# Re-division of SBUF between the layer-0 rotated operand buffer and the Vector product ring

A Trainium2 kernel in raw Bass, reviewed for correctness before it was run.

## The reference

~~~python
import numpy as np
import jax
import jax.numpy as jnp
def _softmax(x, axis=-1):
    return jax.nn.softmax(x, axis=axis)
def _gelu(x):
    return jax.nn.gelu(x, approximate=True)
def _silu(x):
    return jax.nn.silu(x)
def _sigmoid(x):
    return jax.nn.sigmoid(x)
def _layernorm(x, axis=-1, eps=1e-05):
    m = jnp.mean(x, axis=axis, keepdims=True)
    v = jnp.var(x, axis=axis, keepdims=True)
    return (x - m) / jnp.sqrt(v + eps)
def _scatter_add(tgt, idx, src, axis=0):
    return tgt.at[idx].add(src)
def _segment_sum(src, seg, n):
    return jax.ops.segment_sum(src, seg, n)
kernel_name = 'mk_dlrm_tower_d1_rec_r8_1f33e9'
def setup_inputs(seed: int=0):
    np.random.seed(seed)
    _w = jnp.asarray
    def _rec_inputs():
        import jax
        import jax.numpy as jnp
        _tk = jax.random.key(seed)
        dense_ctx = jax.random.normal(jax.random.fold_in(_tk, 190), (512, 16), jnp.float32)
        ids = jnp.stack([jax.random.randint(jax.random.fold_in(_tk, 200 + f), (512,), 0, v, jnp.int32) for f, v in enumerate([1250, 1250, 1250, 125000, 1000, 125000, 1000, 1000, 1250, 1000, 1000, 125000, 12500, 125000, 1000, 1000, 12500, 1250, 1250, 1250, 1000, 12500, 12500, 1250, 125000, 12500, 125000, 1250, 1250, 12500, 1250, 1250])], axis=1)
        tbl_0 = 0.05 * jax.random.normal(jax.random.fold_in(_tk, 500 + 0), (1250, 16), jnp.float32)
        tbl_1 = 0.05 * jax.random.normal(jax.random.fold_in(_tk, 500 + 1), (1250, 16), jnp.float32)
        tbl_2 = 0.05 * jax.random.normal(jax.random.fold_in(_tk, 500 + 2), (1250, 16), jnp.float32)
        tbl_3 = 0.05 * jax.random.normal(jax.random.fold_in(_tk, 500 + 3), (125000, 16), jnp.float32)
        tbl_4 = 0.05 * jax.random.normal(jax.random.fold_in(_tk, 500 + 4), (1000, 16), jnp.float32)
        tbl_5 = 0.05 * jax.random.normal(jax.random.fold_in(_tk, 500 + 5), (125000, 16), jnp.float32)
        tbl_6 = 0.05 * jax.random.normal(jax.random.fold_in(_tk, 500 + 6), (1000, 16), jnp.float32)
        tbl_7 = 0.05 * jax.random.normal(jax.random.fold_in(_tk, 500 + 7), (1000, 16), jnp.float32)
        tbl_8 = 0.05 * jax.random.normal(jax.random.fold_in(_tk, 500 + 8), (1250, 16), jnp.float32)
        tbl_9 = 0.05 * jax.random.normal(jax.random.fold_in(_tk, 500 + 9), (1000, 16), jnp.float32)
        tbl_10 = 0.05 * jax.random.normal(jax.random.fold_in(_tk, 500 + 10), (1000, 16), jnp.float32)
        tbl_11 = 0.05 * jax.random.normal(jax.random.fold_in(_tk, 500 + 11), (125000, 16), jnp.float32)
        tbl_12 = 0.05 * jax.random.normal(jax.random.fold_in(_tk, 500 + 12), (12500, 16), jnp.float32)
        tbl_13 = 0.05 * jax.random.normal(jax.random.fold_in(_tk, 500 + 13), (125000, 16), jnp.float32)
        tbl_14 = 0.05 * jax.random.normal(jax.random.fold_in(_tk, 500 + 14), (1000, 16), jnp.float32)
        tbl_15 = 0.05 * jax.random.normal(jax.random.fold_in(_tk, 500 + 15), (1000, 16), jnp.float32)
        tbl_16 = 0.05 * jax.random.normal(jax.random.fold_in(_tk, 500 + 16), (12500, 16), jnp.float32)
        tbl_17 = 0.05 * jax.random.normal(jax.random.fold_in(_tk, 500 + 17), (1250, 16), jnp.float32)
        tbl_18 = 0.05 * jax.random.normal(jax.random.fold_in(_tk, 500 + 18), (1250, 16), jnp.float32)
        tbl_19 = 0.05 * jax.random.normal(jax.random.fold_in(_tk, 500 + 19), (1250, 16), jnp.float32)
        tbl_20 = 0.05 * jax.random.normal(jax.random.fold_in(_tk, 500 + 20), (1000, 16), jnp.float32)
        tbl_21 = 0.05 * jax.random.normal(jax.random.fold_in(_tk, 500 + 21), (12500, 16), jnp.float32)
        tbl_22 = 0.05 * jax.random.normal(jax.random.fold_in(_tk, 500 + 22), (12500, 16), jnp.float32)
        tbl_23 = 0.05 * jax.random.normal(jax.random.fold_in(_tk, 500 + 23), (1250, 16), jnp.float32)
        tbl_24 = 0.05 * jax.random.normal(jax.random.fold_in(_tk, 500 + 24), (125000, 16), jnp.float32)
        tbl_25 = 0.05 * jax.random.normal(jax.random.fold_in(_tk, 500 + 25), (12500, 16), jnp.float32)
        tbl_26 = 0.05 * jax.random.normal(jax.random.fold_in(_tk, 500 + 26), (125000, 16), jnp.float32)
        tbl_27 = 0.05 * jax.random.normal(jax.random.fold_in(_tk, 500 + 27), (1250, 16), jnp.float32)
        tbl_28 = 0.05 * jax.random.normal(jax.random.fold_in(_tk, 500 + 28), (1250, 16), jnp.float32)
        tbl_29 = 0.05 * jax.random.normal(jax.random.fold_in(_tk, 500 + 29), (12500, 16), jnp.float32)
        tbl_30 = 0.05 * jax.random.normal(jax.random.fold_in(_tk, 500 + 30), (1250, 16), jnp.float32)
        tbl_31 = 0.05 * jax.random.normal(jax.random.fold_in(_tk, 500 + 31), (1250, 16), jnp.float32)
        _rk = jax.random.fold_in(_tk, 7)
        W_top1 = 0.0693375 * jax.random.normal(jax.random.fold_in(_tk, 801), (208, 512), jnp.float32)
        W_top2 = 0.0441942 * jax.random.normal(jax.random.fold_in(_tk, 802), (512, 256), jnp.float32)
        W_top3 = 0.0625 * jax.random.normal(jax.random.fold_in(_tk, 803), (256, 1), jnp.float32)
        b_top1 = jnp.zeros((512,), jnp.float32)
        b_top2 = jnp.zeros((256,), jnp.float32)
        return (dense_ctx, ids, tbl_0, tbl_1, tbl_2, tbl_3, tbl_4, tbl_5, tbl_6, tbl_7, tbl_8, tbl_9, tbl_10, tbl_11, tbl_12, tbl_13, tbl_14, tbl_15, tbl_16, tbl_17, tbl_18, tbl_19, tbl_20, tbl_21, tbl_22, tbl_23, tbl_24, tbl_25, tbl_26, tbl_27, tbl_28, tbl_29, tbl_30, tbl_31, W_top1, b_top1, W_top2, b_top2, W_top3)
    dense_ctx, ids, tbl_0, tbl_1, tbl_2, tbl_3, tbl_4, tbl_5, tbl_6, tbl_7, tbl_8, tbl_9, tbl_10, tbl_11, tbl_12, tbl_13, tbl_14, tbl_15, tbl_16, tbl_17, tbl_18, tbl_19, tbl_20, tbl_21, tbl_22, tbl_23, tbl_24, tbl_25, tbl_26, tbl_27, tbl_28, tbl_29, tbl_30, tbl_31, W_top1, b_top1, W_top2, b_top2, W_top3 = _rec_inputs()
    def _L0_rec_setup():
        import jax, jax.numpy as jnp
        import numpy as np
        B, M, D = (2048, 32, 16)
        LAYERS = [64, 64, 64]
        key = jax.random.key(seed)
        ks = jax.random.split(key, 4)
        inp = {'embeddings': jax.random.normal(ks[0], (B, M, D), dtype=jnp.float32)}
        hk_1 = M
        for i, hk in enumerate(LAYERS):
            scale = (2.0 / (M * hk_1 + hk)) ** 0.5
            inp[f'W{i}'] = jax.random.normal(ks[i + 1], (M, hk_1, hk), dtype=jnp.float32) * scale
            hk_1 = hk
        return inp
    _L0_rec_all = _L0_rec_setup()
    _L0_rec_in = {k: v for k, v in _L0_rec_all.items() if k in ('W0', 'W1', 'W2')}
    del _L0_rec_all
    return {'dense_ctx': dense_ctx, 'ids': ids, 'tbl_0': tbl_0, 'tbl_1': tbl_1, 'tbl_2': tbl_2, 'tbl_3': tbl_3, 'tbl_4': tbl_4, 'tbl_5': tbl_5, 'tbl_6': tbl_6, 'tbl_7': tbl_7, 'tbl_8': tbl_8, 'tbl_9': tbl_9, 'tbl_10': tbl_10, 'tbl_11': tbl_11, 'tbl_12': tbl_12, 'tbl_13': tbl_13, 'tbl_14': tbl_14, 'tbl_15': tbl_15, 'tbl_16': tbl_16, 'tbl_17': tbl_17, 'tbl_18': tbl_18, 'tbl_19': tbl_19, 'tbl_20': tbl_20, 'tbl_21': tbl_21, 'tbl_22': tbl_22, 'tbl_23': tbl_23, 'tbl_24': tbl_24, 'tbl_25': tbl_25, 'tbl_26': tbl_26, 'tbl_27': tbl_27, 'tbl_28': tbl_28, 'tbl_29': tbl_29, 'tbl_30': tbl_30, 'tbl_31': tbl_31, 'W_top1': W_top1, 'b_top1': b_top1, 'W_top2': W_top2, 'b_top2': b_top2, 'W_top3': W_top3, 'L0_rec_W0': _L0_rec_in['W0'], 'L0_rec_W1': _L0_rec_in['W1'], 'L0_rec_W2': _L0_rec_in['W2']}
def reference(dense_ctx, ids, tbl_0, tbl_1, tbl_2, tbl_3, tbl_4, tbl_5, tbl_6, tbl_7, tbl_8, tbl_9, tbl_10, tbl_11, tbl_12, tbl_13, tbl_14, tbl_15, tbl_16, tbl_17, tbl_18, tbl_19, tbl_20, tbl_21, tbl_22, tbl_23, tbl_24, tbl_25, tbl_26, tbl_27, tbl_28, tbl_29, tbl_30, tbl_31, W_top1, b_top1, W_top2, b_top2, W_top3, L0_rec_W0, L0_rec_W1, L0_rec_W2):
    import jax
    import jax.numpy as jnp
    def _L0_rec_ref(embeddings, W0, W1, W2):
        import jax, jax.numpy as jnp
        import numpy as np
        B, M, D = (2048, 32, 16)
        LAYERS = [64, 64, 64]
        x0 = embeddings
        xk = x0
        outs = []
        for W in (W0, W1, W2):
            xk = jax.nn.relu(jnp.einsum('bmd,bhd,mhk->bkd', x0, xk, W))
            outs.append(jnp.sum(xk, axis=2))
        return jnp.concatenate(outs, axis=1)
    e = jnp.stack([tbl_0[ids[:, 0]], tbl_1[ids[:, 1]], tbl_2[ids[:, 2]], tbl_3[ids[:, 3]], tbl_4[ids[:, 4]], tbl_5[ids[:, 5]], tbl_6[ids[:, 6]], tbl_7[ids[:, 7]], tbl_8[ids[:, 8]], tbl_9[ids[:, 9]], tbl_10[ids[:, 10]], tbl_11[ids[:, 11]], tbl_12[ids[:, 12]], tbl_13[ids[:, 13]], tbl_14[ids[:, 14]], tbl_15[ids[:, 15]], tbl_16[ids[:, 16]], tbl_17[ids[:, 17]], tbl_18[ids[:, 18]], tbl_19[ids[:, 19]], tbl_20[ids[:, 20]], tbl_21[ids[:, 21]], tbl_22[ids[:, 22]], tbl_23[ids[:, 23]], tbl_24[ids[:, 24]], tbl_25[ids[:, 25]], tbl_26[ids[:, 26]], tbl_27[ids[:, 27]], tbl_28[ids[:, 28]], tbl_29[ids[:, 29]], tbl_30[ids[:, 30]], tbl_31[ids[:, 31]]], axis=1)
    z = _L0_rec_ref(e, L0_rec_W0, L0_rec_W1, L0_rec_W2)
    z = z.reshape(z.shape[0], -1)
    h = jnp.concatenate([z, dense_ctx], axis=1)
    h = jnp.maximum(h @ W_top1 + b_top1, 0.0)
    h = jnp.maximum(h @ W_top2 + b_top2, 0.0)
    y = h @ W_top3
    return y
_drawn_inputs = setup_inputs
def setup_inputs(seed=0):
    import zlib
    import numpy as np
    out = dict(_drawn_inputs(seed))
    spreads = {'b_top1': (0.0, 2.0), 'b_top2': (0.0, 0.8)}
    factors = {'tbl_0': 8.0,
     'tbl_1': 8.0,
     'tbl_2': 8.0,
     'tbl_3': 8.0,
     'tbl_4': 8.0,
     'tbl_5': 8.0,
     'tbl_6': 8.0,
     'tbl_7': 8.0,
     'tbl_8': 8.0,
     'tbl_9': 8.0,
     'tbl_10': 8.0,
     'tbl_11': 8.0,
     'tbl_12': 8.0,
     'tbl_13': 8.0,
     'tbl_14': 8.0,
     'tbl_15': 8.0,
     'tbl_16': 8.0,
     'tbl_17': 8.0,
     'tbl_18': 8.0,
     'tbl_19': 8.0,
     'tbl_20': 8.0,
     'tbl_21': 8.0,
     'tbl_22': 8.0,
     'tbl_23': 8.0,
     'tbl_24': 8.0,
     'tbl_25': 8.0,
     'tbl_26': 8.0,
     'tbl_27': 8.0,
     'tbl_28': 8.0,
     'tbl_29': 8.0,
     'tbl_30': 8.0,
     'tbl_31': 8.0,
     'L0_rec_W0': 3.779,
     'L0_rec_W1': 8.0,
     'L0_rec_W2': 8.0,
     'dense_ctx': 8.0}
    for name, (base, spread) in spreads.items():
        noise = np.random.default_rng([zlib.crc32(name.encode()), seed]).standard_normal(out[name].shape)
        drawn = base * np.exp(spread * noise) if base else spread * noise
        out[name] = jnp.asarray(drawn.astype(out[name].dtype))
    for name, factor in factors.items():
        out[name] = (out[name] * factor).astype(out[name].dtype)
    return out
~~~

## The kernel before

This version passed the check below.

~~~python
from contextlib import ExitStack
import concourse.bass as bass
from concourse import mybir
F32 = mybir.dt.float32
I32 = mybir.dt.int32
ALU = mybir.AluOpType
ACT = mybir.ActivationFunctionType
AX_X = mybir.AxisListType.X
P = 128
BATCH, FIELDS, DIM, HID = 512, 32, 16, 64
CHUNK = 32
N = CHUNK * DIM
PAIR = 2 * N
PAIRS = BATCH // (2 * CHUNK)
STREAMS = 2
MREP = 4
HROWS = P // MREP
TILES = FIELDS // MREP
HHALF = HID // HROWS
L0TILES = FIELDS // 2 // MREP
QUART = 4
GATHERS = 2 * CHUNK // QUART
F_TOP1, F_TOP2 = 512, 256
BLOCKS = [(0, 0, N, 0, GATHERS // 2), (0, N, N, GATHERS // 2, GATHERS // 2)]
BLOCKS += [(pair, 0, PAIR, 0, GATHERS) for pair in range(1, PAIRS)]
LAST = len(BLOCKS) - 1
def stream(b):
    return BLOCKS[b][0] % STREAMS
def turn(b):
    return sum(1 for a in range(b) if stream(a) == stream(b))
BEGUN = [(0, 0), (1, 0), (0, 1), (1, 1), (2, 0), (0, 2), (1, 2), (2, 1),
         (0, 3), (2, 2), (0, 4), (1, 3), (1, 4), (2, 3),
         (0, 5), (2, 4), (0, 6), (1, 5), (1, 6), (2, 5),
         (0, 7), (2, 6), (0, 8), (1, 7), (1, 8), (2, 7), (2, 8)]
INSIDE = {(0, 1): 4, (0, 2): 2}
SPREAD = [(1, 0), (1, 1), (2, 0), (1, 2), (2, 1), (2, 2)]
POOL_TILES = {(1, 0): 0, (1, 1): 2, (2, 0): 1, (2, 1): 3, (1, 2): 3, (2, 2): 3, (1, 3): 3, (1, 4): 3,
              (2, 3): 3, (2, 4): 3, (1, 5): 3, (1, 6): 4, (2, 5): 4, (2, 6): 5, (1, 7): 4, (1, 8): 5,
              (2, 7): 5, (2, 8): 3}
FIRST_GATHERS = 2 * GATHERS
GATHERS_IN = {(1, 1): (8, 2), (2, 0): (5,), (1, 2): (8, 0, 4), (2, 1): (2, 2, 1), (0, 3): (2,),
              (2, 2): (3, 0, 2), (0, 4): (1,), (1, 3): (10, 0, 0), (1, 4): (7, 0, 0), (2, 3): (2, 2, 3),
              (0, 5): (2,), (2, 4): (2, 1, 2), (0, 6): (1,), (1, 5): (9, 0, 0), (1, 6): (7, 0, 0, 0),
              (2, 5): (3, 2, 3, 0)}
SPLIT = {8: (3, 3, 2), 7: (3, 2, 2), 6: (3, 3), 5: (3, 2), 4: (2, 2), 3: (3,), 2: (2,)}
SPLIT_LAST = (2, 2, 1)
VTILES = 9
PRING = 4
FRING = 3
RRING = 3
GRING = 4
IN_FLIGHT = 3
FIELDS_ORDER = [0, 1, 6, 2, 3, 7, 4, 5]
def vector_units(step):
    layer, b = step
    if layer == 0:
        if b < 2:
            return [(0, 0, 1), (0, 1, 1), (0, 2, 2), (0, L0TILES, 1)]
        return [(0, 0, L0TILES)]
    units = [(0, t, 2) for t in range(0, TILES, 2)] if step in ((1, 0), (1, 1)) else [(0, 0, 3), (0, 3, 3), (0, 6, 2)]
    t = 0
    for nt in SPLIT[TILES - POOL_TILES[step]] if step != BEGUN[-1] else SPLIT_LAST:
        units.append((1, t, nt))
        t += nt
    assert t == TILES - POOL_TILES[step]
    return units
def pool_units(step):
    layer, b = step
    if layer == 0:
        return [(0, L0TILES)] if b > 1 else []
    return [(1, t) for t in range(TILES - POOL_TILES[step], TILES)]
def tensor_units(step):
    v, p = len(vector_units(step)), len(pool_units(step))
    if step[0] == 0:
        return [("v", u) for u in range(v)] + [("p", u) for u in range(p)]
    order, done, tiles = [], 0, 0
    for u in range(v):
        order.append(("v", u))
        tiles += vector_units(step)[u][2]
        while done < p and tiles >= 3 + 2.5 * done and u < v - 1:
            order.append(("p", done))
            done += 1
        if u == v - 2:
            order += [("p", m) for m in range(done, p)]
    return order
def vector_program():
    program = []
    for step in BEGUN:
        mine = [(step, u) for u in range(len(vector_units(step)))]
        if step in INSIDE:
            at = next(i for i, (outer, u) in enumerate(program)
                      if outer == BEGUN[BEGUN.index(step) - 1] and u == INSIDE[step])
            program[at:at] = mine
        else:
            program += mine
    return program
def tensor_program():
    program = []
    for step in BEGUN:
        mine = [(step, who, u) for who, u in tensor_units(step)]
        if step in INSIDE:
            at = program.index((BEGUN[BEGUN.index(step) - 1], "v", INSIDE[step]))
            program[at:at] = mine
        else:
            program += mine
    for step in SPREAD:
        for g in range(HHALF):
            made = VECTOR[spread_after(step, g) - 1]
            at = program.index((made[0], "v", made[1])) + 1
            while program[at][1] == "spread":
                at += 1
            program.insert(at, (step, "spread", g))
    return program
VECTOR = vector_program()
def vectors_to(step):
    return max(i for i, (of, _) in enumerate(VECTOR) if of == step) + 1
def source(step):
    return step[0] - 1, step[1]
FACTORS = list(dict.fromkeys((step, vector_units(step)[u][0]) for step, u in VECTOR))
FACTOR_USED = [max(i for i, (step, u) in enumerate(VECTOR) if (step, vector_units(step)[u][0]) == entry) + 1
               for entry in FACTORS]
def factor_free(entry):
    e = FACTORS.index(entry)
    return FACTOR_USED[e - FRING] if e >= FRING else 0
def spread_after(step, g):
    return max(factor_free((step, g)), min(vectors_to(source(step)) + 1, VECTOR.index((step, 0))))
TENSOR = tensor_program()
ORDER = sorted(BEGUN, key=lambda step: max(i for i, (of, who, u) in enumerate(TENSOR) if of == step))
POOLS = [(step, u) for step in BEGUN for u in range(len(pool_units(step)))]
POOLS_USED = [(step, u) for step, who, u in TENSOR if who == "p"]
assert VECTOR == [(step, u) for step, who, u in TENSOR if who == "v"]
assert sorted(POOLS) == sorted(POOLS_USED)
def pools_to(step):
    return max([i + 1 for i, (of, _) in enumerate(POOLS) if of == step], default=0)
def pools_used_to(step):
    return max([i + 1 for i, (of, _) in enumerate(POOLS_USED) if of == step], default=0)
SPREADS = [(step, g) for step, who, g in TENSOR if who == "spread"]
COPIED = [step for step in BEGUN if step in SPREAD and pool_units(step)]
def places():
    at, out = 0, []
    for step, u in VECTOR:
        nt = vector_units(step)[u][2]
        if at + nt > VTILES:
            at = 0
        over = [j for j, (first, tiles, _) in enumerate(out) if first < at + nt and at < first + tiles]
        out.append((at, nt, over[-1] + 1 if over else 0))
        at += nt
    return out
PLACES = places()
PLANE = [entry for entry in POOLS if entry[0][0]]
PRODUCT_USED = [POOLS_USED.index(entry) + 1 for entry in PLANE]
COLUMNS = [0]
for _step, _u in VECTOR:
    COLUMNS.append(COLUMNS[-1] + vector_units(_step)[_u][2] * BLOCKS[_step[1]][2])
def sum_places():
    places, due = {}, list(ORDER)
    for i in range(len(VECTOR)):
        while due and vectors_to(due[0]) <= i + 1 and COLUMNS[i + 1] - COLUMNS[vectors_to(due[0])] >= 6 * PAIR:
            places.setdefault(i, []).append(due.pop(0))
    return places, due
SUMS_AFTER, SUMS_LAST = sum_places()
RELU_LAG, SPREAD_LAG, RELAY_LAG, OWN_LEAD = PAIR, PAIR, 9 * PAIR, 2 * PAIR
def scalar_program():
    due = []
    for step in BEGUN:
        due.append((COLUMNS[vectors_to(step)] + RELU_LAG, "relu", step, 0))
        for g in range(HHALF if step[0] else 1):
            free = COLUMNS[factor_free((step, g))]
            if step in SPREAD:
                if step in COPIED and g == 1:
                    due.append((COLUMNS[spread_after(step, g)] + SPREAD_LAG, "copy", step, g))
            elif step[0]:
                due.append((max(free, COLUMNS[vectors_to(source(step))] + RELAY_LAG), "put", step, g))
            else:
                first = COLUMNS[VECTOR.index((step, 0))]
                due.append((max(free, first - OWN_LEAD), "put", step, g))
    return [work for _, *work in sorted(due, key=lambda item: item[0])]
SCALAR = scalar_program()
PUT = [(step, g) for what, step, g in SCALAR if what == "put"]
assert [step for what, step, g in SCALAR if what == "relu"] == ORDER
assert [step for what, step, g in SCALAR if what == "copy"] == COPIED
def cin_dlrm(nc, table, ids, first_row, unit, w0a, w0b, w0c, w1, w2, wt1, bt1, wt2, bt2, wt3, dense, out):
    with ExitStack() as ctx:
        def sb(name, shape, dt=F32):
            return ctx.enter_context(nc.sbuf_tensor(name, shape, dt))
        def ps(name, shape):
            return ctx.enter_context(nc.psum_tensor(name, shape, F32))
        def sem(name):
            return ctx.enter_context(nc.semaphore(name))
        fields_dram = [nc.dram_tensor(f"fields{b}", (2 * FIELDS, block[2]), F32).ap()
                       for b, block in enumerate(BLOCKS)]
        ids_sb = sb("ids_sb", [P, PAIRS * GATHERS], I32)
        first_sb = sb("first_sb", [P, 1], I32)
        index = sb("index", [P, PAIRS * GATHERS], I32)
        gathered = sb("gathered", [P, GRING, GATHERS, DIM])
        own = [sb(f"own{s}", [P, PAIR]) for s in range(STREAMS)]
        rotated = [sb(f"rotated{s}", [P, L0TILES, PAIR]) for s in range(STREAMS)]
        opposite = [sb(f"opposite{s}", [P, 2, PAIR // QUART]) for s in range(STREAMS)]
        fields = [sb(f"fields_sb{s}", [P, TILES, PAIR]) for s in range(STREAMS)]
        hidden = [sb(f"hidden{s}", [P, HHALF, PAIR]) for s in range(STREAMS)]
        relu_out = [sb(f"relu_out{n}", [P, N]) for n in range(RRING)]
        vz = sb("vz", [P, VTILES, PAIR])
        pz = sb("pz", [P, PRING, PAIR])
        oz = sb("oz", [P, PAIR // QUART])
        unit_sb = sb("unit_sb", [P, P])
        w0a_sb = sb("w0a_sb", [P, L0TILES * HID])
        w0b_sb = sb("w0b_sb", [P, L0TILES * HID])
        w0c_sb = sb("w0c_sb", [P, MREP, HID])
        w_sb = [sb("w0_sb", [P, L0TILES, HID]),
                sb("w1_sb", [P, HHALF * TILES, HID]), sb("w2_sb", [P, HHALF * TILES, HID])]
        feats = [sb(f"feats{layer}", [P, PAIRS, CHUNK]) for layer in range(3)]
        wt3_sb = sb("wt3_sb", [P, F_TOP2 // P])
        bt1_sb = sb("bt1_sb", [P, F_TOP1 // P])
        bt2_sb = sb("bt2_sb", [P, F_TOP2 // P])
        wt1_sb = rotated[0][:, 0, 0:F_TOP1]
        wt1d_sb = rotated[0][:, 0, F_TOP1:2 * F_TOP1]
        wt2_sb = rotated[0][:, 1, :].rearrange("p (m n) -> p m n", n=F_TOP2)
        stack01 = rotated[0][:, 2, 0:BATCH]
        stack2 = rotated[0][:, 2, BATCH:2 * BATCH]
        top1 = vz[:, 0:2, :].rearrange("p a (m n) -> p (a m) n", n=BATCH)
        top2 = vz[:, 2, :].rearrange("p (m n) -> p m n", n=BATCH)
        y_sb = vz[0:1, 3, 0:BATCH]
        factor = [ps(f"factor{n}", [P, 2, N]) for n in range(FRING)]
        acc = ps("acc", [P, 2, N])
        ids_in = sem("ids_in")
        index_ready = sem("index_ready")
        rows_in = [sem(f"rows_in{b}") for b in range(len(BLOCKS))]
        scratch_in = [[sem(f"scratch_in{s}_{c}") for c in range(2)] for s in range(STREAMS)]
        own_in = [sem(f"own_in{s}") for s in range(STREAMS)]
        rotated_in = [[sem(f"rotated_in{s}_{t}") for t in range(L0TILES)] for s in range(STREAMS)]
        opposite_in = [sem(f"opposite_in{s}") for s in range(STREAMS)]
        fields_in = [[sem(f"fields_in{s}_{t}") for t in range(TILES)] for s in range(STREAMS)]
        w0_in, w0_ready, w1_in, w2_in = sem("w0_in"), sem("w0_ready"), sem("w1_in"), sem("w2_in")
        unit_in = sem("unit_in")
        top_in, stack01_in, stack2_in = sem("top_in"), sem("stack01_in"), sem("stack2_in")
        factor_put, factor_spread, hidden_copied = sem("factor_put"), sem("factor_spread"), sem("hidden_copied")
        vz_ready, vz_used = sem("vz_ready"), sem("vz_used")
        pz_ready, pz_used = sem("pz_ready"), sem("pz_used")
        relu_done, sums_done = sem("relu_done"), sem("sums_done")
        relayed = [[sem(f"relayed{s}_{g}") for g in range(HHALF)] for s in range(STREAMS)]
        top1_ps, top1_done = sem("top1_ps"), sem("top1_done")
        top2_ps, top2_done = sem("top2_ps"), sem("top2_done")
        y_ps, y_done, out_done = sem("y_ps"), sem("y_done"), sem("out_done")
        def factor_of(step, g):
            half = BLOCKS[step[1]][2] // 2
            return factor[FACTORS.index((step, g)) % FRING][:, :, 0:half]
        def acc_of(step, ab):
            return acc[ab * HID:(ab + 1) * HID, ORDER.index(step) % 2, 0:BLOCKS[step[1]][2] // 2]
        def relu_of(step):
            return relu_out[ORDER.index(step) % RRING][:, 0:BLOCKS[step[1]][2] // 2]
        def hidden_of(step, g):
            _, col, cols, _, _ = BLOCKS[step[1]]
            return hidden[stream(step[1])][:, g, col:col + cols]
        def landed(b):
            return 16 * (turn(b) + 1)
        def relay_count(step):
            return 32 * sum(1 for of in BEGUN[:BEGUN.index(step) + 1] if of not in SPREAD and of[0]
                            and stream(of[1]) == stream(step[1]))
        def top1_bank(m):
            return factor[m // 2][:, m % 2, :]
        def top2_bank(m):
            return factor[2][:, m, :]
        block = ctx.enter_context(nc.Block())
        @block.sync
        def _(sp):
            sp.dma_start(ids_sb[:, :], ids).then_inc(ids_in, 16)
            sp.dma_start(first_sb[:, :], first_row).then_inc(ids_in, 16)
            sp.dma_start(w0a_sb[:, :], w0a).then_inc(w0_in, 16)
            sp.dma_start(w0b_sb[:, :], w0b).then_inc(w0_in, 16)
            sp.dma_start(w0c_sb[:, :, :], w0c).then_inc(w0_in, 16)
            sp.dma_start(unit_sb[:, :], unit).then_inc(unit_in, 16)
            sp.dma_start(w_sb[1][:, :, :], w1).then_inc(w1_in, 16)
            sp.dma_start(w_sb[2][:, :, :], w2).then_inc(w2_in, 16)
            sp.dma_start(wt3_sb[:, :], wt3).then_inc(top_in, 16)
            sp.dma_start(bt1_sb[:, :], bt1).then_inc(top_in, 16)
            sp.dma_start(bt2_sb[:, :], bt2).then_inc(top_in, 16)
            def scratch(b):
                pair, _, _, first, rows = BLOCKS[b]
                sp.wait_ge(rows_in[b], 16 * rows)
                for c in range(2):
                    copy = fields_dram[b][c * FIELDS:(c + 1) * FIELDS, :]
                    sp.dma_start(copy.rearrange("m (q x) -> (m q) x", q=QUART),
                                 gathered[:, pair % GRING, first:first + rows, :].rearrange("p b d -> p (b d)")) \
                      .then_inc(scratch_in[stream(b)][c], 16)
            def layer0_operands(b):
                _, col, cols, _, _ = BLOCKS[b]
                span, s = fields_dram[b], stream(b)
                sp.wait_ge(scratch_in[s][0], landed(b))
                if b > 2:
                    before = (0, max(a for a in range(b) if stream(a) == s))
                    sp.wait_ge(vz_ready, vectors_to(before))
                    sp.wait_ge(factor_put, PUT.index((before, 0)) + 1)
                    sp.wait_ge(pz_ready, pools_to(before))
                sp.dma_start(own[s][:, col:col + cols],
                             span[0:FIELDS, None, :].broadcast_to([FIELDS, MREP, cols])).then_inc(own_in[s], 16)
                sp.wait_ge(scratch_in[s][1], landed(b))
                quarter = cols // QUART
                both = bass.AP(span.tensor, span.offset, [[quarter, P], [FIELDS // 2 * cols, 2], [1, quarter]])
                sp.dma_start(opposite[s][:, :, col // QUART:col // QUART + quarter], both) \
                  .then_inc(opposite_in[s], 16)
                sent = [own_in[s], opposite_in[s]]
                for t in range(L0TILES):
                    turned = bass.AP(span.tensor, span.offset + MREP * t * cols,
                                     [[cols, FIELDS], [cols, MREP], [1, cols]])
                    if len(sent) >= IN_FLIGHT:
                        sp.wait_ge(sent[-IN_FLIGHT], landed(b))
                    sp.dma_start(rotated[s][:, t, col:col + cols], turned).then_inc(rotated_in[s][t], 16)
                    sent.append(rotated_in[s][t])
            def field_tiles(b, first=0, end=TILES):
                _, col, cols, _, _ = BLOCKS[b]
                span, s = fields_dram[b], stream(b)
                if b > 2 and first == 0:
                    before = (2, max(a for a in range(b) if stream(a) == s))
                    sp.wait_ge(vz_ready, vectors_to(before))
                    sp.wait_ge(pz_ready, pools_to(before))
                for k in range(first, end):
                    t = FIELDS_ORDER[k]
                    each = bass.AP(span.tensor, span.offset + MREP * t * cols,
                                   [[0, HROWS], [cols, MREP], [1, cols]])
                    if k >= IN_FLIGHT:
                        sp.wait_ge(fields_in[s][FIELDS_ORDER[k - IN_FLIGHT]], landed(b))
                    sp.dma_start(fields[s][:, t, col:col + cols], each).then_inc(fields_in[s][t], 16)
            for b in range(2):
                scratch(b)
                layer0_operands(b)
                field_tiles(b)
            scratch(2)
            layer0_operands(2)
            field_tiles(2)
            for b in range(3, len(BLOCKS), 2):
                scratch(b)
                layer0_operands(b)
                scratch(b + 1)
                layer0_operands(b + 1)
                field_tiles(b)
                field_tiles(b + 1)
            sp.wait_ge(vz_ready, vectors_to((0, LAST - 1)))
            sp.dma_start(wt1_sb, wt1[0:2 * HID, :]).then_inc(top_in, 16)
            sp.dma_start(wt1d_sb[0:HID + DIM, :], wt1[2 * HID:3 * HID + DIM, :]).then_inc(top_in, 16)
            sp.dma_start(stack2[HID:HID + DIM, :], dense).then_inc(top_in, 16)
            sp.dma_start(wt2_sb, wt2.rearrange("(m p) n -> p m n", p=P)).then_inc(top_in, 16)
            half_cols = BATCH // 2
            for layer in range(2):
                sp.wait_ge(sums_done, ORDER.index((layer, LAST)) + 1)
                for ab in range(2):
                    sp.dma_start(stack01[layer * HID:(layer + 1) * HID, ab * half_cols:(ab + 1) * half_cols],
                                 feats[layer][ab * HID:(ab + 1) * HID, :, :].rearrange("p c j -> p (c j)")) \
                      .then_inc(stack01_in, 16)
            sp.wait_ge(sums_done, len(ORDER))
            for ab in range(2):
                sp.dma_start(stack2[0:HID, ab * half_cols:(ab + 1) * half_cols],
                             feats[2][ab * HID:(ab + 1) * HID, :, :].rearrange("p c j -> p (c j)")) \
                  .then_inc(stack2_in, 16)
        @block.gpsimd
        def _(pool):
            def gather(i):
                pair, j = divmod(i, GATHERS)
                b = next(b for b, (of, _, _, first, rows) in enumerate(BLOCKS)
                         if of == pair and first <= j < first + rows)
                if j == 0 and pair >= GRING:
                    before = max(a for a in range(len(BLOCKS)) if BLOCKS[a][0] == pair - GRING)
                    for c in range(2):
                        pool.wait_ge(scratch_in[stream(before)][c], landed(before))
                nc.gpsimd.indirect_dma_start(
                    gathered[:, pair % GRING, j, :], None, table,
                    bass.IndirectOffsetOnAxis(ap=index[:, i:i + 1], axis=0)).then_inc(rows_in[b], 16)
            def opposite_product(step):
                _, col, cols, _, _ = BLOCKS[step[1]]
                s, quarter = stream(step[1]), cols // QUART
                at = slice(col // QUART, col // QUART + quarter)
                pool.wait_ge(opposite_in[s], landed(step[1]))
                if step[1] > 2:
                    pool.wait_ge(pz_used, pools_used_to((0, step[1] - 1)))
                nc.gpsimd.tensor_tensor(oz[:, 0:quarter], opposite[s][:, 0, at], opposite[s][:, 1, at],
                                        ALU.mult).then_inc(pz_ready, 1)
            def product(step, u):
                _, col, cols, _, _ = BLOCKS[step[1]]
                s = stream(step[1])
                g, t = pool_units(step)[u]
                if step[0] == 1:
                    pool.wait_ge(fields_in[s][t], landed(step[1]))
                if u == 0 and step in SPREAD:
                    pool.wait_ge(hidden_copied, COPIED.index(step) + 1)
                elif u == 0:
                    pool.wait_ge(relayed[s][g], relay_count(step))
                at = PLANE.index((step, u))
                if at >= PRING:
                    pool.wait_ge(pz_used, PRODUCT_USED[at - PRING])
                nc.gpsimd.tensor_tensor(pz[:, at % PRING, 0:cols], fields[s][:, t, col:col + cols],
                                        hidden_of(step, g), ALU.mult).then_inc(pz_ready, 1)
            pool.wait_ge(ids_in, 32)
            nc.gpsimd.tensor_tensor(index[:, :], ids_sb[:, :], first_sb[:, :].broadcast_to([P, PAIRS * GATHERS]),
                                    ALU.add).then_inc(index_ready, 1)
            pool.wait_ge(index_ready, 1)
            for i in range(FIRST_GATHERS):
                gather(i)
            sent = FIRST_GATHERS
            for step, u in POOLS:
                if step in GATHERS_IN:
                    for i in range(sent, sent + GATHERS_IN[step][u]):
                        gather(i)
                    sent += GATHERS_IN[step][u]
                if step[0] == 0:
                    opposite_product(step)
                else:
                    product(step, u)
            assert sent == PAIRS * GATHERS, sent
        @block.vector
        def _(dve):
            dve.wait_ge(w0_in, 48)
            nc.vector.tensor_tensor(w_sb[0][:, :, :].rearrange("p t k -> p (t k)"), w0a_sb[:, :], w0b_sb[:, :],
                                    ALU.add).then_inc(w0_ready, 1)
            def product(i):
                step, u = VECTOR[i]
                layer, b = step
                _, col, cols, _, _ = BLOCKS[b]
                s = stream(b)
                g, t, nt = vector_units(step)[u]
                at, _, free = PLACES[i]
                if free:
                    dve.wait_ge(vz_used, free)
                if layer == 0 and t == L0TILES:
                    quarter = cols // QUART
                    part = slice(col // QUART, col // QUART + quarter)
                    dve.wait_ge(opposite_in[s], landed(b))
                    nc.vector.tensor_tensor(vz[:, at, 0:quarter], opposite[s][:, 0, part], opposite[s][:, 1, part],
                                            ALU.mult).then_inc(vz_ready, 1)
                    return
                if step in SPREAD:
                    dve.wait_ge(factor_spread, SPREADS.index((step, g)) + 1)
                    if g == 1 and step in COPIED:
                        dve.wait_ge(hidden_copied, COPIED.index(step) + 1)
                else:
                    dve.wait_ge(factor_put, PUT.index((step, g)) + 1)
                for tile in range(t, t + nt):
                    if layer == 0:
                        dve.wait_ge(rotated_in[s][tile], landed(b))
                    elif layer == 1 and g == 0:
                        dve.wait_ge(fields_in[s][tile], landed(b))
                src = fields[s] if layer else rotated[s]
                half = cols // 2
                nc.vector.tensor_tensor(vz[:, at:at + nt, 0:cols].rearrange("p t (a n) -> p t a n", n=half),
                                        src[:, t:t + nt, col:col + cols].rearrange("p t (a n) -> p t a n", n=half),
                                        factor_of(step, g)[:, None, :, :].broadcast_to([P, nt, 2, half]),
                                        ALU.mult).then_inc(vz_ready, 1)
            def dim_sums(step):
                layer, b = step
                pair, col, cols, _, _ = BLOCKS[b]
                first, count = col // DIM // 2, cols // DIM // 2
                dve.wait_ge(relu_done, ORDER.index(step) + 1)
                nc.vector.tensor_reduce(feats[layer][:, pair, first:first + count],
                                        relu_of(step).rearrange("p (b d) -> p b d", d=DIM),
                                        op=ALU.add, axis=AX_X).then_inc(sums_done, 1)
            for i in range(len(VECTOR)):
                product(i)
                for done in SUMS_AFTER.get(i, []):
                    dim_sums(done)
            for done in SUMS_LAST:
                dim_sums(done)
        @block.scalar
        def _(act):
            def put_factor(step, g):
                _, col, cols, _, _ = BLOCKS[step[1]]
                s = stream(step[1])
                if factor_free((step, g)):
                    act.wait_ge(vz_ready, factor_free((step, g)))
                if step[0] == 0:
                    act.wait_ge(own_in[s], landed(step[1]))
                    src = own[s][:, col:col + cols]
                else:
                    act.wait_ge(relayed[s][g], relay_count(step))
                    src = hidden_of(step, g)
                nc.scalar.activation(factor_of(step, g), src.rearrange("p (a n) -> p a n", a=2),
                                     ACT.Copy).then_inc(factor_put, 1)
            def copy_hidden(step, g):
                act.wait_ge(factor_spread, SPREADS.index((step, g)) + 1)
                before = source(step)
                if pool_units(before):
                    act.wait_ge(pz_ready, pools_to(before))
                nc.scalar.activation(hidden_of(step, g).rearrange("p (a n) -> p a n", a=2), factor_of(step, g),
                                     ACT.Copy).then_inc(hidden_copied, 1)
            def relu(step):
                n = ORDER.index(step)
                act.wait_ge(vz_used, vectors_to(step))
                if pool_units(step):
                    act.wait_ge(pz_used, pools_used_to(step))
                if n >= RRING:
                    layer, b = before = ORDER[n - RRING]
                    act.wait_ge(sums_done, n - RRING + 1)
                    if (layer + 1, b) in SPREAD:
                        act.wait_ge(factor_spread, SPREADS.index(((layer + 1, b), 1)) + 1)
                    elif layer < 2:
                        for g in range(HHALF):
                            act.wait_ge(relayed[stream(b)][g], relay_count((layer + 1, b)))
                half = BLOCKS[step[1]][2] // 2
                nc.scalar.activation(relu_of(step), acc[:, n % 2, 0:half], ACT.Relu).then_inc(relu_done, 1)
            def relay(step):
                _, col, cols, _, _ = BLOCKS[step[1]]
                s = stream(step[1])
                act.wait_ge(relu_done, ORDER.index(step) + 1)
                for g in range(HHALF):
                    for ab in range(2):
                        row, at = ab * HID + g * HROWS, col + ab * cols // 2
                        act.dma_start(hidden[s][:, g, at:at + cols // 2],
                                      relu_of(step)[row:row + HROWS, None, :]
                                      .broadcast_to([HROWS, MREP, cols // 2])).then_inc(relayed[s][g], 16)
            for what, step, g in SCALAR:
                if what == "put":
                    put_factor(step, g)
                elif what == "copy":
                    copy_hidden(step, g)
                else:
                    relu(step)
                    if step[0] < 2 and (step[0] + 1, step[1]) not in SPREAD:
                        relay(step)
            act.wait_ge(top_in, 112)
            for m in range(F_TOP1 // P):
                act.wait_ge(top1_ps, m + 1)
                nc.scalar.activation(top1[:, m, :], top1_bank(m),
                                     ACT.Relu, bias=bt1_sb[:, m:m + 1]).then_inc(top1_done, 1)
            for m in range(F_TOP2 // P):
                act.wait_ge(top2_ps, m + 1)
                nc.scalar.activation(top2[:, m, :], top2_bank(m), ACT.Relu,
                                     bias=bt2_sb[:, m:m + 1]).then_inc(top2_done, 1)
            act.wait_ge(y_ps, 1)
            nc.scalar.activation(y_sb, acc[0:1, 0, :], ACT.Copy).then_inc(y_done, 1)
            act.wait_ge(y_done, 1)
            for ab in range(2):
                act.dma_start(out.rearrange("(c a j) o -> o a c j", a=2, j=CHUNK)[:, ab, :, :],
                              y_sb[:, ab * (BATCH // 2):(ab + 1) * (BATCH // 2)]
                              .rearrange("o (c j) -> o c j", j=CHUNK)).then_inc(out_done, 16)
            act.wait_ge(out_done, 32)
        @block.tensor
        def _(pe):
            def spread(step, g):
                before, half = source(step), BLOCKS[step[1]][2] // 2
                pe.wait_ge(relu_done, ORDER.index(before) + 1)
                if factor_free((step, g)):
                    pe.wait_ge(vz_ready, factor_free((step, g)))
                for ab in range(2):
                    row = ab * HID + g * HROWS
                    last = nc.tensor.matmul(factor_of(step, g)[:, ab, :], unit_sb[row:row + HROWS, :],
                                            relu_of(before)[row:row + HROWS, :], start=True, stop=True)
                last.then_inc(factor_spread, 1)
            def contract(step, who, u, start, stop):
                layer, b = step
                cols = BLOCKS[b][2]
                half, quarter = cols // 2, cols // QUART
                if start and ORDER.index(step) >= 2:
                    pe.wait_ge(relu_done, ORDER.index(step) - 1)
                if who == "v":
                    g, t, nt = vector_units(step)[u]
                    i = VECTOR.index((step, u))
                    pe.wait_ge(vz_ready, i + 1)
                    at = PLACES[i][0]
                    pieces = [(g * TILES + t + j, vz[:, at + j, 0:cols]) for j in range(nt)]
                    quarters = vz[:, at, 0:quarter]
                else:
                    g, t = pool_units(step)[u]
                    pe.wait_ge(pz_ready, POOLS.index((step, u)) + 1)
                    pieces = [(g * TILES + t, pz[:, PLANE.index((step, u)) % PRING, 0:cols])] if layer else []
                    quarters = oz[:, 0:quarter]
                if layer == 0 and t == L0TILES:
                    pieces = []
                    for q in (0, 2, 1, 3):
                        part = slice(q % 2 * quarter, (q % 2 + 1) * quarter)
                        last = nc.tensor.matmul(acc_of(step, q // 2)[:, part], w0c_sb[:, q, :], quarters,
                                                start=False, stop=q % 2 == 1)
                for j, (kt, z) in enumerate(pieces):
                    for ab in range(2):
                        last = nc.tensor.matmul(acc_of(step, ab), w_sb[layer][:, kt, :],
                                                z[:, ab * half:(ab + 1) * half],
                                                start=start and j == 0, stop=stop and j == len(pieces) - 1)
                last.then_inc(vz_used if who == "v" else pz_used, 1)
            pe.wait_ge(w0_ready, 1)
            pe.wait_ge(w1_in, 16)
            pe.wait_ge(w2_in, 16)
            pe.wait_ge(unit_in, 16)
            for at, (step, who, u) in enumerate(TENSOR):
                if who == "spread":
                    spread(step, u)
                else:
                    mine = [k for k, item in enumerate(TENSOR) if item[0] == step and item[1] != "spread"]
                    contract(step, who, u, at == mine[0], at == mine[-1])
            pe.wait_ge(top_in, 112)
            pe.wait_ge(stack01_in, 64)
            pe.wait_ge(vz_ready, len(VECTOR))
            for m in range(F_TOP1 // P):
                nc.tensor.matmul(top1_bank(m), wt1_sb[:, m * P:(m + 1) * P], stack01, start=True, stop=False)
            pe.wait_ge(stack2_in, 32)
            for m in range(F_TOP1 // P):
                nc.tensor.matmul(top1_bank(m), wt1d_sb[0:HID + DIM, m * P:(m + 1) * P], stack2[0:HID + DIM, :],
                                 start=False, stop=True).then_inc(top1_ps, 1)
            for m in range(F_TOP2 // P):
                for j in range(F_TOP1 // P):
                    if m == 0:
                        pe.wait_ge(top1_done, j + 1)
                    last = nc.tensor.matmul(top2_bank(m), wt2_sb[:, j, m * P:(m + 1) * P],
                                            top1[:, j, :], start=j == 0, stop=j == F_TOP1 // P - 1)
                last.then_inc(top2_ps, 1)
            for m in range(F_TOP2 // P):
                pe.wait_ge(top2_done, m + 1)
                last = nc.tensor.matmul(acc[0:1, 0, :], wt3_sb[:, m:m + 1], top2[:, m, :],
                                        start=m == 0, stop=m == F_TOP2 // P - 1)
            last.then_inc(y_ps, 1)
def kernel(**inputs):
    import numpy as np
    import concourse.bacc as bacc
    from concourse.bass_utils import run_bass_kernel_spmd
    tables = [inputs[f"tbl_{f}"] for f in range(FIELDS)]
    first = np.cumsum([0] + [t.shape[0] for t in tables[:-1]])
    table = np.concatenate([np.asarray(t) for t in tables], axis=0)
    ids = np.array(inputs["ids"]).reshape(PAIRS, QUART, GATHERS, FIELDS)
    ids[0] = ids[0].reshape(2, 2, 2, GATHERS // 2, FIELDS).transpose(0, 2, 1, 3, 4).reshape(ids[0].shape)
    ids = np.ascontiguousarray(ids.transpose(3, 1, 0, 2).reshape(P, PAIRS * GATHERS))
    first_row = np.ascontiguousarray(np.repeat(first.astype(np.int32), QUART)[:, None])
    w0 = np.asarray(inputs["L0_rec_W0"])
    w0a = np.zeros((FIELDS, MREP, L0TILES, HID), w0.dtype)
    w0b = np.zeros((FIELDS, MREP, L0TILES, HID), w0.dtype)
    h = np.arange(FIELDS)
    for r in range(FIELDS // 2):
        w0a[:, r % MREP, r // MREP] = w0[h, (h + r) % FIELDS]
        if r:
            w0b[:, r % MREP, r // MREP] = w0[(h + r) % FIELDS, h]
    w0c = np.zeros((FIELDS, MREP, MREP, HID), w0.dtype)
    for i in range(MREP):
        w0c[:, i, i] = w0[h, (h + FIELDS // 2) % FIELDS]
    unit = np.zeros((HHALF * 2, HROWS, HROWS, MREP), np.float32)
    unit[:, np.arange(HROWS), np.arange(HROWS)] = 1
    def upper(w):
        w = np.asarray(w).reshape(TILES, MREP, HHALF, HROWS, HID).transpose(3, 1, 2, 0, 4)
        return np.ascontiguousarray(w.reshape(P, HHALF * TILES, HID))
    def columns(v, tiles):
        return np.ascontiguousarray(np.asarray(v).reshape(tiles, P).T)
    dense = np.asarray(inputs["dense_ctx"]).reshape(PAIRS, 2, CHUNK, DIM).transpose(3, 1, 0, 2)
    arrays = {
        "table": table, "ids": ids, "first_row": first_row, "unit": unit.reshape(P, P),
        "w0a": w0a.reshape(P, -1), "w0b": w0b.reshape(P, -1),
        "w0c": w0c.reshape(P, MREP, HID),
        "w1": upper(inputs["L0_rec_W1"]), "w2": upper(inputs["L0_rec_W2"]),
        "wt1": np.asarray(inputs["W_top1"]), "bt1": columns(inputs["b_top1"], F_TOP1 // P),
        "wt2": np.asarray(inputs["W_top2"]), "bt2": columns(inputs["b_top2"], F_TOP2 // P),
        "wt3": columns(inputs["W_top3"], F_TOP2 // P),
        "dense": np.ascontiguousarray(dense.reshape(DIM, BATCH)),
    }
    nc = bacc.Bacc("TRN2", target_bir_lowering=False, num_devices=1)
    arrays = {f"in_{k}": np.ascontiguousarray(v) for k, v in arrays.items()}
    args = [nc.dram_tensor(k, v.shape, mybir.dt.from_np(v.dtype), kind="ExternalInput").ap()
            for k, v in arrays.items()]
    out = nc.dram_tensor("out_y", (BATCH, 1), F32, kind="ExternalOutput").ap()
    cin_dlrm(nc, *args, out)
    r = run_bass_kernel_spmd(nc, [arrays], core_ids=[0])
    return r.results[0]["out_y"]
~~~

## The change

The Vector product ring `vz` grows from 9 to 12 tiles, so that VectorE can run further ahead of the matmuls that consume its products. The room comes from the layer-0 operands: both streams now share one `rotated` buffer, because each block needs its rotated fields only during its short layer-0 step. The list keeps two entries, so every `rotated[s]` expression and the top-MLP weight aliases stay as they are.

~~~diff
--- before.py
+++ after.py
@@ -43,9 +43,9 @@
               (0, 5): (2,), (2, 4): (2, 1, 2), (0, 6): (1,), (1, 5): (9, 0, 0), (1, 6): (7, 0, 0, 0),
               (2, 5): (3, 2, 3, 0)}
 SPLIT = {8: (3, 3, 2), 7: (3, 2, 2), 6: (3, 3), 5: (3, 2), 4: (2, 2), 3: (3,), 2: (2,)}
 SPLIT_LAST = (2, 2, 1)
-VTILES = 9
+VTILES = 12
 PRING = 4
 FRING = 3
 RRING = 3
 GRING = 4
@@ -193,9 +193,9 @@
         first_sb = sb("first_sb", [P, 1], I32)
         index = sb("index", [P, PAIRS * GATHERS], I32)
         gathered = sb("gathered", [P, GRING, GATHERS, DIM])
         own = [sb(f"own{s}", [P, PAIR]) for s in range(STREAMS)]
-        rotated = [sb(f"rotated{s}", [P, L0TILES, PAIR]) for s in range(STREAMS)]
+        rotated = [sb("rotated", [P, L0TILES, PAIR])] * 2
         opposite = [sb(f"opposite{s}", [P, 2, PAIR // QUART]) for s in range(STREAMS)]
         fields = [sb(f"fields_sb{s}", [P, TILES, PAIR]) for s in range(STREAMS)]
         hidden = [sb(f"hidden{s}", [P, HHALF, PAIR]) for s in range(STREAMS)]
         relu_out = [sb(f"relu_out{n}", [P, N]) for n in range(RRING)]
~~~

## The check

The check is the build for the chip, then a run in the instruction-level simulator with its race detector on. The run must end, and the outputs must be finite and agree with the reference within bounds. The ways it can end:

A. it passes
B. a data race: two accesses to the same memory (SBUF, PSUM or DRAM) that nothing orders, a PSUM bank conflict among them
C. a semaphore race: a wait that different increments can meet, or an increment or clear that is not ordered with a wait and can change what the wait sees
D. deadlock or hang: instructions wait on each other for ever, whether the build finds the cycle, the simulator stops, or the run times out
E. NaN or inf turns up in an output or on the way
F. wrong values: finite, but they differ from the reference by more than the check allows
G. a read of memory that was never written or still holds another tile's data, or an access out of bounds
H. the build refuses the kernel: no space, an operand or instruction that the hardware rules do not allow, or a check of the builder such as low-precision accumulation
I. the chip stops the program with an error

## The review, before the run

**Space.** `rotated` was 2 × 4 × 4 KiB = 32 KiB per partition and becomes 16 KiB. `vz` goes from 36 to 48 KiB. The SBUF sum falls from about 203.5 to about 199.5 KiB, and the Trainium skill's SBUF page leaves about 208 KiB usable on trn2. The build should accept it. PSUM is unchanged at 3 × 2 + 2 = 8 banks.

**The `vz` ring.** `places()` recomputes the slots. Each unit waits `vz_used` for the last unit that overlaps its tiles, and TensorE consumes units in `VECTOR` order by the assert. `top1`, `top2` and `y_sb` alias tiles 0 to 3 and are written only after the top-layer matmuls, which follow every contraction on TensorE. This is safe.

**Counts.** `rotated_in[s][t]` is still per stream, and `landed(b)` is 16 × (turn + 1). No increment or wait moved apart from the `vz_used` waits that `places()` recomputes, so neither a new deadlock nor an ambiguous wait is likely.

**The shared `rotated` buffer.** This deserves the least trust. SP DMAs write it with `sp.dma_start(rotated[s][:, t, col:col + cols], turned)`. VectorE reads it as `src = fields[s] if layer else rotated[s]`. Write-after-read protection is only this:

- `if b > 2:` followed by
- `before = (0, max(a for a in range(b) if stream(a) == s))` and
- `sp.wait_ge(vz_ready, vectors_to(before))`.

The guard knows only the previous block of the same stream. That was exact with two buffers. With one buffer the previous user is block b−1, usually of the other stream.

*Block 2 (pair 1, stream 1, columns 0:1024).* The guard is skipped because b = 2. Blocks 0 and 1 (stream 0) use columns 0:512 and 512:1024 of the same bytes.

- Before the write, SP waits on `rows_in[2]`, `scratch_in[1]`, the DMA throttles, and the `fields_in[0]` waits of `field_tiles(0)` and `field_tiles(1)`, whose own `b > 2` guard is also skipped.
- `rows_in[2]` comes from the first 32 gathers, issued before any Pool product.
- None of these depends on VectorE, so nothing orders the DMA after the products of (0,0) and (0,1).
- The (0,1) products are placed inside (1,0) by `INSIDE = {(0, 1): 4, ...}`, so VectorE reads columns 512:1024 rather late.

*Write against write.* In `layer0_operands(0)` and `(1)`, the `IN_FLIGHT` throttle waits for `own`, `opposite` and tile 0 only. SP has no wait on `rotated_in` for tiles 1 to 3 of those blocks before block 2 overwrites them. The Trainium skill's DMA page says that sharing a queue does not order two DMAs; whether SP's `fields_in` waits on later DMAs cover these tiles is not traced here.

*Block 3.* It waits for `vectors_to((0, 1))`, not (0,2). Its last needed gather is issued at the start of (1,2) on Pool, before that product's waits. The intervening `opposite_product((0, 2))` needs only `opposite_in`. The (0,2) reads of `rotated` are therefore unordered with block 3's writes.

*Block 4.* It waits for (0,2) and not for (0,3). The same pattern repeats to block 8.

*Tail.* `sp.wait_ge(vz_ready, vectors_to((0, LAST - 1)))` waits for (0,7), the last user of the old `rotated[0]`. `wt1_sb`, `wt1d_sb`, `wt2_sb` and the stacks alias that buffer, which (0,8) now also reads. The weight DMAs can land under (0,8)'s reads.

If the timing overlaps, the values are wrong as well. VectorE would multiply one block's `own` factor by another block's rotated rows, or by top weights. All of these are finite. The race detector should stop the run before any output comparison.

**Other suspicions.** `own`, `opposite`, `fields` and `hidden` remain per stream with guards that match. Every `rotated` byte is written before it is read, so no NaN arises. Shapes and dtypes are unchanged, as are the matmul start and stop flags.

Chances: A 2%, B 92%, C 1%, D 1%, E 0.5%, F 2%, G 1%, H 0.5%, I 0%.

Forecast: B

## The result

The version failed with a data race.

~~~text
RaceCondition: Single-core race (core 0)
WRITE(rotated) without proper synchronization with prior op READ(rotated) which is DVE instruction #2, but this WRITE is only synchronized with DVE instructions through #0. The current op is SDMA packets on HWDGE queue of SP (qSPDynamicHW) engines 0,1,2,3,4,5,6,7,8,9,10,11,12,13,14,15 (#47 on engine 0).
Prior Instruction I-927 : DVE TensorTensor wait:S[rotated_in0_0]>=16 out=[dt.float32@vz_set:[[12288, 128], [1, 512]]] in=[dt.float32@rotated_set:[[4096, 128], [1, 512]], dt.float32@factor0_set:[[1024, 128], [512, 2], [1, 256]]] op=AluOpType.mult  update:S[vz_ready]++1
Current Instruction I-124 :  SP DMACopy out=[dt.float32@rotated_set:[[4096, 128], [1, 1], [1, 1024]]] in=[dt.float32@fields2_set:[[1024, 32], [1024, 4], [1, 1024]]] queue=qSPDynamicHW mode=Copy oob_is_err=True cce_op=AluOpType.bypass single_packet=False ant_dge_precooked=False  update:S[rotated_in1_0]+=16
~~~

## Why

**The fault.** `rotated = [sb("rotated", [P, L0TILES, PAIR])] * 2` makes `rotated[0]` and `rotated[1]` the same bytes. The orderings around them were written for two buffers. In `layer0_operands`, the only wait that protects earlier Vector reads stands under `if b > 2:` and names `max(a for a in range(b) if stream(a) == s)`, the previous block of the same stream. With one buffer, the previous user can be a block of the other stream.

**The read in the message.**
- It waits `S[rotated_in0_0]>=16`, which is stream 0, tile 0. `landed(0)` is 16 and `landed(1)` is 32, so the block is 0.
- It reads 512 columns, and block 0 has `cols` = N = 512.
- Its factor is `factor0`, the slot of entry 0 of `FACTORS`.
- It is therefore the product of `(0, 0)` on tile 0. It increments `vz_ready`.

**The write in the message.**
- It moves 1024 columns from `fields2`, which is `fields_dram[2]`, and increments `rotated_in1_0`.
- It is therefore block 2, tile 0. Block 2 is pair 1, so its stream is 1.
- Its 1024 columns cover the 512 columns of the read.

**Why nothing orders them.** For b = 2 the guard is skipped. The guards of `field_tiles(0)`, `field_tiles(1)` and of the earlier `layer0_operands` calls are skipped too, so SP has not yet waited on `vz_ready` at all. Its other waits are on `rows_in`, `scratch_in`, `own_in`, `opposite_in`, `fields_in` and, through the throttle, tile 0's `rotated_in`. Block 2 needs gathers 16 to 31. `FIRST_GATHERS` is 2 × 16 = 32, so all of them are issued before Pool's first layer product. No path from SP leads back to the Vector product, which agrees with "only synchronized with DVE instructions through #0". What instruction #0 is, the message does not say.

**The rest of the pattern, read from the code and not run.**
- Blocks 3 to 8 wait for a same-stream block, while the last reader of the bytes is block b−1.
- At the tail, `sp.wait_ge(vz_ready, vectors_to((0, LAST - 1)))` waits for `(0, 7)`, although `(0, 8)` now reads the bytes that `wt1_sb` and its neighbours alias.

**`VTILES = 12` is not the cause.** `places()` recomputes the slots and their waits. The line also takes 12 KiB more per partition.

**Repair.** No repair is shown. The smallest change with a run behind it is to take back both changed lines, because that version passed. Restoring only the two buffers and keeping 12 tiles would need about 199.5 + 16 = 215.5 KiB per partition, above the roughly 208 KiB that the review took as usable.

To keep one buffer (not run), put this before the loop over `rotated` tiles, beside the present guard:

`if b > 1: sp.wait_ge(vz_ready, vectors_to((0, b - 1)))`

Also change the tail wait to `vectors_to((0, LAST))`. Blocks 0 and 1 use disjoint columns, so b = 1 needs no wait. The products of `(0, b - 1)` wait for all four of that block's `rotated_in` semaphores, so this wait also orders the earlier tile writes. By the code it would cure the race rather than hide it, at the price of loading the layer-0 operands later.

**Not settled.** The run does not show whether any value was overwritten before its read, whether the checker would also flag the write-after-write pairs, or what the guarded version costs in time.

## On a chip

Yes, it could do harm: SP's DMA of block 2 can land in `rotated` before VectorE has read blocks 0 and 1, and the products would then mix fields of different blocks into finite wrong values. This rests on the code, which has no wait between the two, and on the Trainium skill's big-picture page, which says engines run independently unless a semaphore joins them. How often the overlap would occur on a chip is not shown.

## The review in hindsight

The review was right, and it named the very pair of accesses that the tool reported. The deciding step was to ask what the reuse guard knows: "The guard knows only the previous block of the same stream." It then took block 2, saw that the guard is skipped there, and followed SP's other waits back to the first 32 gathers to show that "None of these depends on VectorE".

It also separated what the change left sound, namely the `vz` slots, the semaphore counts, and the space at about 199.5 KiB, from what the change broke.

Its claim for block 3 holds when counted. For block 3, gathers 32 to 47 are needed. Pool has issued 15 of these 16 after `(2, 0)`, and the last comes at the start of `(1, 2)`, before that product's wait. The throttle in `layer0_operands` waits only for `own`, `opposite` and tile 0, as the review said. The run stopped at the first race, so these places were not exercised.

## What to carry to other kernels

When two buffers are merged into one, look for every guard that finds the previous user by stream, parity or slot, and for every "first use" exemption such as `if b > 2`. Check each against every user of the bytes that may still be outstanding, reads and DMA writes alike; such a user may belong to the other stream. Keeping the list indexing unchanged hides this, because the code still reads as if there were two buffers. Follow aliases of the merged buffer as well, and their waits.
